# A change to a kernel

A Trainium2 kernel in raw Bass. Each change is traced through the code before it is run; then its result is given, and at the end why.

## The inputs

The reference program's inputs, by name, type and shape:

~~~text
x: float32 [32, 100, 256]
ctx_1024: float32 [32, 361, 256]
L0_xattn_Wq: float32 [256, 256]
L0_xattn_bq: float32 [256]
L0_xattn_Wkv: float32 [256, 512]
L0_xattn_bkv: float32 [512]
L0_ffn_centroids: float32 [8, 256]
L0_ffn_ln_g: float32 [8, 256]
L0_ffn_ln_b: float32 [8, 256]
L0_ffn_w1: float32 [8, 1024, 256]
L0_ffn_b1: float32 [8, 1024]
L0_ffn_w2: float32 [8, 256, 1024]
L0_ffn_b2: float32 [8, 256]
L1_xattn_Wq: float32 [256, 256]
L1_xattn_bq: float32 [256]
L1_xattn_Wk: float32 [256, 256]
L1_xattn_bk: float32 [256]
L1_xattn_Wv: float32 [256, 256]
L1_xattn_bv: float32 [256]
L1_xattn_Wo: float32 [256, 256]
L1_xattn_bo: float32 [256]
L1_xattn_g0: float32 [256]
L1_xattn_b0: float32 [256]
L1_xattn_g1: float32 [256]
L1_xattn_b1: float32 [256]
L1_ffn_Wg: float32 [8, 256]
L1_ffn_W1: float32 [8, 1024, 256]
L1_ffn_b1: float32 [8, 1024]
L1_ffn_Wo: float32 [256, 512]
L1_ffn_bo: float32 [256]
~~~

## The kernel

This version passes the check below. Parts that the changes do not touch are left out, as marked.

~~~python
from contextlib import ExitStack
import concourse.bass as bass
from concourse import mybir
ALU = mybir.AluOpType
ACT = mybir.ActivationFunctionType
F32 = mybir.dt.float32
BF16 = mybir.dt.bfloat16
F32R = mybir.dt.float32r
I32 = mybir.dt.int32
AX_X = mybir.AxisListType.X
NB, LQ, LK, D = 32, 100, 361, 256
DC = D // 128
LKP = LK + LK % 2
KTILES = [(0, 121), (121, 120), (241, 120)]
E = 8
# ... lines 16 to 26 left out
class Batch:
    def __init__(self, r, p, low):
        self.r, self.p, self.low = r, p, low
    def count(self, n, c=0):
        return self.r * (2 * n) + (self.p * n + c)
    @property
    def at(self):
        return self.r * 2 + self.p
    def plus(self, k):
        q = self.p + k
        return Batch(self.r + q // 2, q % 2, self.low + k)
def fixed(b):
    return Batch(b // 2, b % 2, b)
LOOP_FROM, LOOP_TO = 4, NB - 4
ROWS = 32
GROUPS = 128 // ROWS
def run_steps(engine, step):
    def peeled(t):
        step(fixed(t + 2).plus(-2), 0 <= t + 1 < NB, t + 2 < NB, 0 <= t < NB, 0 <= t - 1 < NB)
# ... lines 46 to 60 left out
        self.engine, self.sem, self.base, self.n = engine, sem, 0, 0
# ... lines 62 to 69 left out
def attention(nc, layer, t, env):
# ... lines 71 to 73 left out
    PER = DC * HT
# ... lines 75 to 77 left out
    NP = H // 2
# ... lines 79 to 81 left out
    LAG = 2 * layer
    RC = layer * DC
# ... lines 84 to 88 left out
    def head_at(pos):
        rows, chunk, m = place(pos)
        return (chunk * 128 + rows.start) // HD + m
    POS = {head_at(pos): pos for pos in range(H)}
    sems = []
    with ExitStack() as ctx:
        def sb(name, shape, dt=F32):
            return ctx.enter_context(nc.sbuf_tensor(tag + name, shape, dt))
# ... lines 97 to 101 left out
        bvb = sb("bvb", [LQ, D])
        ident = sb("ident", [128, 128])
        neg_ident = sb("neg_ident", [LQ, LQ], BF16)
        ones_bf = sb("ones_bf", [128, 128], BF16)
        if layer == 0:
            mask = sb("mask", [128, HT])
            mask_bf = sb("mask_bf", [128, HT], BF16)
        powers = sb("powers", [LQ, 2])
        ct = [sb(f"ct{p}", [128, DC, LKP]) for p in range(2)]
        ch = [sb(f"ch{p}", [128, DC, LKP], F32R) for p in range(2)]
# ... lines 112 to 118 stand in the diff
        QM = [sb(f"QM{p}", [128, DC, HT, LQ], F32R) for p in range(2)]
        QL = sb("QL", [128, DC, HT, LQ], F32R)
        KF = sb("KF", [128, DC, LKP])
        KT = [sb(f"KT{p}", [128, DC, LKP], F32R) for p in range(2)]
        KL = [sb(f"KL{p}", [128, DC, LKP], F32R) for p in range(2)]
        V = [sb(f"V{p}", [128, 3, H, VW]) for p in range(2)]
        mx = sb("mx", [LQ, H], BF16)
        mxr = sb("mxr", [LQ, DC, 128], BF16)
        mxT = sb("mxT", [128, DC, LQ], BF16)
        MXM = sb("MXM", [128, DC, HT, LQ], BF16) if layer == 0 else mxT[:].unsqueeze(2)
# ... lines 129 to 135 stand in the diff
        NL = 2 if layer == 0 else 4
        APPLIED = (0, 1) if layer == 0 else (0, 3)
        mv = [sb(f"mv{k}", [LQ, 2]) for k in range(NL)]
        ve = [sb(f"ve{k}", [LQ, 1]) for k in range(NL)]
        rstd = [sb(f"rstd{k}", [LQ, 2 if layer == 0 and k == 1 else 1]) for k in range(NL)]
        nmr = [sb(f"nmr{k}", [LQ, 1]) for k in range(NL)]
        if layer == 0:
            xp = sb("xp", [LQ, D])
            var2 = sb("var2", [LQ, 1])
            rstd2 = sb("rstd2", [LQ, 1])
        keep = sb("keep", [LQ, D])
        rows = sb("rows", [128, DC, E])
# ... lines 148 to 156 left out
        ST = ctx.enter_context(nc.psum_tensor(tag + "ST", [128, GROUPS, 512], F32))
        SM = ctx.enter_context(nc.psum_tensor(tag + "SM", [128, 2, 512], F32))
        M0 = ctx.enter_context(nc.psum_tensor(tag + "M0", [128, 512], F32))
        M1 = ctx.enter_context(nc.psum_tensor(tag + "M1", [128, 512], F32))
# ... lines 161 to 165 left out
        AFF = (RC + DC) * LQ
        loaded = sem("loaded")
        rest_loaded = sem("rest_loaded")
        xp_ready = sem("xp_ready")
# ... lines 170 to 175 left out
        xT_sb = sem("xT_sb")
# ... lines 177 to 221 left out
        oT_ps = sem("oT_ps")
        oT_sb = sem("oT_sb")
        wo_ps = sem("wo_ps")
        wo_used = sem("wo_used")
# ... lines 226 to 228 left out
        first = [(bq, t["bq"]), (bk, t["bk"]), (ident, t["ident"]), (wq, t["wq"]), (wv, t["wv"])]
        if layer == 0:
            first += [(mask, t["mask"])]
        rest = [(bvb, t["bv"].partition_broadcast(LQ)), (rows, t["rows"])]
# ... lines 233 to 237 left out
        REST_LOADED = 16 * len(rest)
        block = ctx.enter_context(nc.Block())
        @block.sync
        def _(sp):
            def load(b):
                if b.low >= 2:
                    sp.wait_ge(cl_ready, b.count(1, -1))
                sp.dma_start(ct[b.p][:], t["ctx"][bass.ds(b.at, 1)].rearrange("o p c k -> p (o c) k")
                             ).then_inc(ct_loaded[b.p], 16)
            def store(b):
                sp.wait_ge(keep_ready, b.count(1, 1))
                sp.dma_start(t["keep"][bass.ds(b.at * LQ, LQ), :], keep[:]).then_inc(keep_stored, 16)
                if layer == 1:
                    sp.wait_ge(x3_ready, b.count(1, 1))
                    sp.dma_start(t["x_rows"][bass.ds(b.at * LQ, LQ), :],
                                 X[0:LQ, bass.ds(b.at, 1), :].rearrange("q o d -> q (o d)")).then_inc(x_stored, 16)
# ... lines 254 to 256 left out
            load(fixed(0))
            for dst, src in first:
                sp.dma_start(dst[:], src).then_inc(loaded, 16)
            load(fixed(1))
            for dst, src in rest:
                sp.dma_start(dst[:], src).then_inc(rest_loaded, 16)
            if layer == 0:
                sp.dma_start(X[0:LQ, 4:NB], t["x"][4:NB].rearrange("b q d -> q b d")).then_inc(x_rest_loaded, 16)
            for b in range(2, AHEAD):
                load(fixed(b))
            with sp.Fori(0, E) as i:
                for p in range(2):
                    load(Batch(i, p, p).plus(AHEAD))
                    store(Batch(i, p, p))
                sp.dma_start(env["w1"][:, bass.ds(i, 1)].rearrange("p o c f -> p (o c f)"),
                             t["w1"][:, bass.ds(i, 1)].rearrange("p o c f -> p (o c f)")).then_inc(w1_loaded, 16)
            with sp.Fori(E, (NB - 6) // 2) as i:
                for p in range(2):
                    load(Batch(i, p, p).plus(AHEAD))
                    store(Batch(i, p, p))
            for b in range(NB - 6, NB):
                if b + AHEAD < NB:
                    load(fixed(b + AHEAD))
                store(fixed(b))
# ... lines 281 to 285 left out
        def _(pe):
# ... lines 287 to 291 left out
            def project_k(b, h):
# ... lines 293 to 296 left out
                summed(M1[:, 0:LKP], [(w(wkh), x(ch)), (w(wkh), x(cl)), (w(wkl), x(ch))]).then_inc(k_ps, 1)
# ... lines 298 to 303 left out
                return summed(M[0:n, c0:c0 + D], [(x(ch), w(wvh)), (x(ch), w(wvl)), (x(cl), w(wvh))])
            def first_k(b):
                pe.wait_ge(cl_ready, b.count(1, 1))
                project_k(b, 0)
            def front(b):
                pe.wait_ge(xh_ready, b.count(1, 1))
                if b.low == 1:
                    pe.wait_ge(v_evac, 2)
                    if layer == 1:
                        pe.wait_ge(qtok_ready, 1)
                for c in range(DC):
# ... lines 315 to 322 stand in the diff
                    for c in range(DC):
                        last = nc.tensor.matmul(M0[:, h * LQ:(h + 1) * LQ], wq[:, c, h * 128:(h + 1) * 128],
                                                xT[:, c, :], start=(c == 0), stop=(c == DC - 1))
                last.then_inc(q_ps, 1)
                pe.wait_ge(k_evac, b.count(2, 2))
                project_v(b, 1, M1, 0)
            def project_rest(b):
                project_v(b, 2, M1, D).then_inc(v_ps, 1)
            def project_first(b):
                pe.wait_ge(qf_ready, b.count(1, 1))
                last = project_v(b, 0, M0, 0)
                if layer == 1:
                    for c in range(DC):
                        last = nc.tensor.transpose(M0[0:LQ, D + c * 128:D + (c + 1) * 128], qf[:, c, :], ident[:])
                last.then_inc(v_ps, 1)
            def score_rows(b, j):
# ... lines 339 to 342 left out
                for half in range(2):
                    rows, chunk, m = place(half * NP + j)
                    last = nc.tensor.matmul(SM[0:LQ, half, 0:LKP], QM[b.p][rows, chunk, m, :], KT[b.p][rows, chunk, :],
                                            start=True, stop=True)
                last.then_inc(sm_ps, 1)
            def max_columns(b):
                pe.wait_ge(mxr_ready, b.count(1, 1))
                for c in range(DC):
                    last = nc.tensor.matmul(ST[:, 1, c * LQ:(c + 1) * LQ], mxr[:, c, :], neg_ident[:],
                                            start=True, stop=True)
                last.then_inc(mxT_ps, 1)
            def scores(b, s):
                k0, n = KTILES[s]
                if s == 0:
# ... lines 357 to 359 left out
                    if b.low >= 1:
                        pe.wait_ge(norm_read, b.count(1))
                if b.low >= 1 or s >= 1:
                    pe.wait_ge(exp_done, b.count(NS, s))
                for r in range(GROUPS):
                    rows = place(PER * r)[0]
                    nc.tensor.matmul(ST[0:n, r, 0:PER * LQ], ones_bf[rows, 0:n], MXM[rows, :, :, :],
                                     start=True, stop=False)
                for k, (K, Q) in enumerate(((KT[b.p], QM[b.p]), (KT[b.p], QL), (KL[b.p], QM[b.p]))):
                    for t in range(0, PER, HT):
                        for r in range(GROUPS):
                            rows, chunk, _ = place(PER * r + t)
                            last = nc.tensor.matmul(ST[0:n, r, t * LQ:(t + HT) * LQ], K[rows, chunk, k0:k0 + n],
                                                    Q[rows, chunk, :, :], start=False, stop=(k == 2 and t + HT == PER))
                last.then_inc(st_ps, 1)
            def values(b, kt):
                n = KTILES[kt][1]
                pe.wait_ge(exp_done, b.count(NS, kt + 1))
                for g in range(NG):
                    for j in range(HG):
                        h = g * HG + j
                        last = nc.tensor.matmul(M0[VW * j:VW * (j + 1), g * LQ:(g + 1) * LQ],
# ... lines 382 to 384 left out
            def out_transposes(b, out, routed):
                if out:
                    pe.wait_ge(o1_ready, b.count(1, 1))
                    for c in range(DC):
                        last = nc.tensor.transpose(M1[:, c * LQ:(c + 1) * LQ], o1[:, c * 128:(c + 1) * 128],
                                                   ident[0:LQ, 0:LQ])
                if routed:
                    src = keep if layer else xp
                    pe.wait_ge(xp_ready if layer == 0 else keep_ready, b.count(1, 1 - LAG))
                    for c in range(DC):
                        last = nc.tensor.transpose(M1[:, (RC + c) * LQ:(RC + c + 1) * LQ],
                                                   src[:, c * 128:(c + 1) * 128], ident[0:LQ, 0:LQ])
                last.then_inc(oT_ps, 1)
            def out_product(b, out, routed):
                if b.low == 0:
                    pe.wait_ge(rest_loaded, REST_LOADED)
                pe.wait_ge(oT_sb, b.count(1, 1))
                for c in range(DC):
                    if out:
                        last = nc.tensor.matmul(M1[0:LQ, 0:D], oT[:, c, :], wo[:, c, :],
                                                start=(c == 0), stop=(c == DC - 1))
                for c in range(DC):
                    if routed:
                        last = nc.tensor.matmul(M1[0:LQ, AFF:AFF + E], oT[:, RC + c, :], rows[:, c, :],
                                                start=(c == 0), stop=(c == DC - 1))
                last.then_inc(wo_ps, 1)
            def free_m0(nxt, fr):
                if fr:
                    pe.wait_ge(v_evac, nxt.count(2, 2))
                    if layer == 1:
# ... lines 415 to 421 stand in the diff
                nxt, nxt2, prev = b.plus(1), b.plus(2), b.plus(-1)
                def rows_of(*pairs):
# ... lines 424 to 435 stand in the diff
                if fr:
                    project_rest(nxt)
                    project_first(nxt)
                rows_of(*((1,), (0,))[layer])
                if back:
                    scores(b, 1)
                rows_of(*((2,), (1,))[layer])
                if back:
                    free_m0(nxt, fr)
                    values(b, 0)
                rows_of(*((3,), ())[layer])
# ... lines 447 to 460 stand in the diff
                rows_of(*((6,), (3,))[layer])
                if ahead:
                    start_k(nxt, nxt2, prev, tail)
                rows_of(*((7,), ())[layer])
                if back:
                    pe.wait_ge(avs_copied, b.count(1, 1))
                    for g in range(NG):
                        last = nc.tensor.transpose(ST[0:LQ, 0, g * 128:(g + 1) * 128], avs[:, g, :], ident[:])
                    last.then_inc(avt_ps, 1)
            pe.wait_ge(w_split, 2)
            first_k(fixed(0))
# ... lines 472 to 477 stand in the diff
                    out_transposes(fixed(b), False, True)
                    out_product(fixed(b), False, True)
        @block.scalar
        def _(act):
            def copy_k(b, h):
                act.wait_ge(kl_ready, b.count(1))
                act.wait_ge(k_ps, b.count(2, h + 1))
                nc.scalar.activation(KF[:, h, :], M1[:, 0:LKP], ACT.Identity, bias=bk[:, h:h + 1]
                                     ).then_inc(k_evac, 1)
            def split_k(b):
                act.wait_ge(k_evac, b.count(2, 2))
                if b.low >= 2:
                    act.wait_ge(st_ps, b.count(NS, -NS))
                nc.scalar.activation(KT[b.p][:], KF[:], ACT.Copy).then_inc(kt_ready, 1)
                act.wait_ge(qf_ready, b.count(1, 1))
                if layer == 0:
                    nc.scalar.activation(q_hi[:], qf[:], ACT.Copy).then_inc(q_hi_ready, 1)
                else:
                    nc.scalar.activation(QM[b.p][:, :, 0, :], qf[:], ACT.Copy).then_inc(qm_ready, 1)
            def high_context(b):
                act.wait_ge(ct_loaded[b.p], b.r * 16 + 16)
                if b.low >= 2:
                    act.wait_ge(v_ps, b.count(2, -2))
                nc.scalar.activation(ch[b.p][:], ct[b.p][:], ACT.Copy).then_inc(ch_ready, 1)
            def copy_v(b, kt, M, c0):
                n = KTILES[kt][1]
                return nc.scalar.activation(V[b.p][0:n, kt, :, 0:HD],
                                            M[0:n, c0:c0 + D].rearrange("p (h d) -> p h d", h=H), ACT.Copy)
            def xrow(b):
                return X[0:LQ, bass.ds(b.at, 1), :].rearrange("q o d -> q (o d)")
            def normed(out, k, b, src):
                act.wait_ge(nmr_ready[k], b.count(1, 1))
                return nc.scalar.activation(out, src, ACT.Identity, bias=nmr[k][:], scale=rstd[k][:, 0:1])
# ... lines 511 to 513 left out
            def attended_rows(b):
                act.wait_ge(oT_ps, b.count(1))
                act.wait_ge(x_done, b.count(1))
                normed(xp[:], 1, b, xrow(b)).then_inc(xp_ready, 1)
            def kept(b):
                if layer == 0:
                    act.wait_ge(xp_ready, b.count(1, 1))
                    act.wait_ge(rstd2_ready, b.count(1, 1))
                    act.wait_ge(keep_stored, b.count(16))
                    nc.scalar.activation(keep[:], xp[:], ACT.Copy, scale=rstd2[:]).then_inc(keep_ready, 1)
                    return
                act.wait_ge(keep_stored, b.count(16))
                if b.low >= 1:
                    act.wait_ge(oT_ps, b.count(1, 2))
                normed(keep[:], 3, b, xrow(b)).then_inc(keep_ready, 1)
# ... lines 529 to 536 stand in the diff
                act.wait_ge(ql_ready, b.count(1))
                for h in range(DC):
                    last = nc.scalar.activation(qf[:, h, :], M0[:, h * LQ:(h + 1) * LQ], ACT.Identity,
                                                bias=bq[:, h:h + 1])
                last.then_inc(qf_ready, 1)
                split_k(b)
            def values_out(b):
                if b.low >= 2:
                    act.wait_ge(av_ps, b.count(1, -1))
                act.wait_ge(v_ps, b.count(2, 1))
                copy_v(b, 1, M1, 0)
                copy_v(b, 2, M1, D).then_inc(v_evac, 1)
                act.wait_ge(v_ps, b.count(2, 2))
                copy_v(b, 0, M0, 0).then_inc(v_evac, 1)
                if layer == 1:
                    if b.low >= 2:
                        act.wait_ge(qtok_used, b.count(1, -1))
                    nc.scalar.activation(qtok[b.p][:], M0[0:LQ, D:2 * D], ACT.Copy).then_inc(qtok_ready, 1)
            def copy_out(b, c0, c1):
                act.wait_ge(oT_ps, b.count(1, 1))
                act.wait_ge(wo_ps, b.count(1))
                nc.scalar.activation(oT[:, c0:c1, :], M1[:, c0 * LQ:c1 * LQ].rearrange("p (c q) -> p c q", q=LQ),
                                     ACT.Copy).then_inc(oT_sb, 1)
            def max_columns(b):
                act.wait_ge(mxT_ps, b.count(1, 1))
                if layer == 0:
                    act.wait_ge(mxm_ready, b.count(1))
                elif b.low >= 1:
                    act.wait_ge(st_ps, b.count(NS))
                nc.scalar.activation(mxT[:], ST[:, 1, 0:DC * LQ].rearrange("p (c q) -> p c q", c=DC), ACT.Copy
                                     ).then_inc(mxT_ready if layer == 0 else mxm_ready, 1)
# ... lines 568 to 573 stand in the diff
                    copy_k(b.plus(1), 1)
                if back:
                    max_columns(b)
                if fr:
                    projected(b.plus(1))
                if back:
                    act.wait_ge(av_ps, b.count(1))
                for s in range(NS):
                    if back:
                        n = KTILES[s][1]
                        act.wait_ge(st_ps, b.count(NS, s + 1))
                        nc.scalar.activation(Pr[0:n, s, :].rearrange("p (r q) -> p r q", r=GROUPS),
                                             ST[0:n, :, 0:PER * LQ], ACT.Exp, scale=SCALE).then_inc(exp_done, 1)
                    if fr and s == 0:
# ... lines 588 to 594 stand in the diff
                        kept(b.plus(-1))
                    if ahead and s == 2:
                        input_rows(b.plus(2))
                if back:
                    act.wait_ge(av_ps, b.count(1, 1))
                    act.wait_ge(avt_ps, b.count(1))
                    nc.scalar.activation(avs[:], M0[:, 0:NG * LQ].rearrange("p (g q) -> p g q", g=NG), ACT.Copy
                                         ).then_inc(avs_copied, 1)
                if ahead:
                    copy_k(b.plus(2), 0)
                if layer == 1 and tail and b.plus(-2).low >= 0:
                    kept(b.plus(-2))
            act.wait_ge(loaded, FIRST_LOADED)
            act.wait_ge(wk_loaded, 16)
            nc.scalar.activation(wkh[:], wk, ACT.Copy).then_inc(w_high, 1)
            nc.scalar.activation(wvh[:], wv, ACT.Copy).then_inc(w_high, 1)
            high_context(fixed(0))
            act.wait_ge(pads_set, 4)
# ... lines 613 to 618 stand in the diff
                copy_out(fixed(NB + 1), DC, 2 * DC)
        @block.gpsimd
        def _(pool):
            def wait_apart():
                pool.sem_inc(pool_turns, 1)
            def power(k, b):
                pool.wait_ge(var_ready[k], b.count(1, 1))
                if k in APPLIED:
                    pool.wait_ge(xh_ready if k == 0 else keep_ready, b.count(1))
                n = rstd[k].shape[1]
# ... lines 629 to 641 left out
            def xrow(b):
                return X[0:LQ, bass.ds(b.at, 1), :].rearrange("q o d -> q (o d)")
            def value_bias(b):
                if b.low == 0:
                    pool.wait_ge(rest_loaded, REST_LOADED)
# ... lines 647 to 654 left out
            def attended_twice(b):
                pool.wait_ge(xp_ready, b.count(1, 1))
                wait_apart()
                nc.gpsimd.tensor_tensor(xrow(b), xrow(b), xp[:], ALU.add).then_inc(x_done, 1)
            def query_bias(b):
                if b.low == 0:
                    pool.wait_ge(rest_loaded, REST_LOADED)
# ... lines 662 to 667 left out
            def gather_rows(b):
                if b.low >= 2:
                    pool.wait_ge(x2_done, b.count(1, -1))
                wait_apart()
                nc.gpsimd.tensor_copy(gidx[b.p][:], env["slots"][:, bass.ds(b.at, 1)]).then_inc(gidx_ready, 1)
            def gather(b):
                pool.wait_ge(gidx_ready, b.count(1, 1))
                wait_apart()
                nc.gpsimd.indirect_dma_start(yg[b.p][:], None, t["ys"], bass.IndirectOffsetOnAxis(gidx[b.p][:], 0)
                                             ).then_inc(yg_loaded[b.p], 16)
            def low_parts(b):
                pool.wait_ge(kt_ready, b.count(1, 1))
                if b.low >= 2:
# ... lines 681 to 687 left out
            def low_context(b):
                pool.wait_ge(ch_ready, b.count(1, 1))
                if b.low >= 2:
                    pool.wait_ge(v_ps, b.count(2, -2))
                nc.gpsimd.tensor_tensor(cl[b.p][:], ct[b.p][:], ch[b.p][:], ALU.subtract).then_inc(cl_ready, 1)
            def masked_low(b):
                if b.low >= 1:
# ... lines 695 to 704 left out
            def masked_max(b):
                pool.wait_ge(mxT_ready, b.count(1, 1))
                if b.low >= 1:
# ... lines 708 to 711 left out
            def residual1(b):
                row = X[0:LQ, bass.ds(b.at, 1), :].rearrange("q o d -> q (o d)")
                pool.wait_ge(o3_ready, b.count(1, 1))
                nc.gpsimd.tensor_tensor(row, row, o3[:], ALU.add).then_inc(x3_ready, 1)
            def step(b, fr, ahead, back, tail):
                nxt, nxt2, prev, prev2 = b.plus(1), b.plus(2), b.plus(-1), b.plus(-2)
                ends = layer == 1 and tail and prev2.low >= 0
                if back and layer == 0:
# ... lines 720 to 722 left out
                if tail and layer == 0:
                    attended(prev)
                if tail and layer == 0:
                    power(1, prev)
                if tail and layer == 1:
                    power(1, prev)
                if fr:
                    low_parts(nxt)
                if ahead and layer == 1:
                    if tail:
                        pool.wait_ge(o1_ready, prev.count(1, 1))
# ... lines 734 to 740 left out
                if tail and layer == 0:
                    attended_twice(prev)
                if ahead and layer == 1 and nxt2.low + 1 < NB:
                    gather_rows(nxt2.plus(1))
# ... lines 745 to 752 left out
                if ahead and layer == 1 and nxt2.low + 1 < NB:
                    gather(nxt2.plus(1))
                if back and layer == 1:
                    queries_added(b)
            if layer == 1:
                for b in range(2):
                    gather_rows(fixed(b))
                    gather(fixed(b))
# ... lines 761 to 771 left out
            nc.gpsimd.tensor_scalar(neg_ident[:], ident[0:LQ, 0:LQ], -1.0 / HD, 0.0, ALU.mult, ALU.add
                                    ).then_inc(pads_set, 1)
            pool.wait_ge(pads_set, 4)
            low_context(fixed(0))
            power(0, fixed(0))
            run_steps(pool, step)
            if layer == 1:
                power(2, fixed(NB - 1))
                residual1(fixed(NB - 1))
                power(3, fixed(NB - 1))
        @block.vector
        def _(dve):
# ... lines 784 to 787 left out
            def norm_stats(k, b, src):
                moments(src)
                variance(k, b)
            def moments(src):
                wait_apart()
                link.counted(V_.bn_stats(st[:], src))
# ... lines 794 to 802 left out
            def xrow(b):
                return X[0:LQ, bass.ds(b.at, 1), :].rearrange("q o d -> q (o d)")
            def input_stats(b):
                if layer == 1:
                    dve.wait_ge(yg_loaded[b.p], b.r * 16 + 16)
                    V_.scalar_tensor_tensor(xrow(b), yg[b.p][:], env["alpha"][:, bass.ds(b.at, 1)], xrow(b),
# ... lines 809 to 811 left out
            def masked_queries(b):
                dve.wait_ge(qf_ready, b.count(1, 1))
                if b.low >= 2:
# ... lines 815 to 825 left out
            def repeat_max(b):
                dve.wait_ge(max_done, b.count(NP, NP))
                dve.wait_ge(mxT_ps, b.count(1))
                for c in range(DC):
                    heads = mx[:].rearrange("q (r c m) -> q c r m", r=GROUPS, c=DC)[:, c]
                    out = mxr[:, c, :].rearrange("q (r m d) -> q r m d", r=GROUPS, d=HD)
                    last = V_.tensor_copy(out, heads.unsqueeze(3).to_broadcast([LQ, GROUPS, HT, HD]))
                last.then_inc(mxr_ready, 1)
            def normalise(b):
# ... lines 835 to 837 left out
                mm = ST[0:LQ, 0, :].rearrange("q (h w) -> q h w", h=H)
# ... lines 839 to 841 left out
            def residual(b):
                if layer == 0:
                    if b.low == 0:
# ... lines 845 to 847 left out
                if b.low == 0:
                    dve.wait_ge(rest_loaded, REST_LOADED)
# ... lines 850 to 852 left out
            def scaled(out, k, src, gain):
                return V_.scalar_tensor_tensor(out, src, mv[k][:, 0:1], gain, ALU.subtract, ALU.mult)
            def shifted(out, k, shift):
                return V_.scalar_tensor_tensor(out, out, rstd[k][:], shift, ALU.mult, ALU.add)
            def tail1a(b):
                dve.wait_ge(oT_ps, b.count(1))
                dve.wait_ge(wo_used, b.count(1))
                link(scaled(o1[:], 1, o[:], g0b[:]))
            def tail1c(b):
                rstd_of(1, b)
                shifted(o1[:], 1, b0b[:]).then_inc(o1_ready, 1)
                dve.wait_ge(o1_ready, b.count(1, 1))
            def take_product(b, out, routed):
                dve.wait_ge(wo_ps, b.count(1, 1))
# ... lines 867 to 875 stand in the diff
                link(V_.scalar_tensor_tensor(o2[:], o2[:], 0.0, o1[:], ALU.max, ALU.add))
                norm_stats(2, b, o2[:])
                dve.wait_ge(x3_ready, b.count(1))
                link(scaled(o3[:], 2, o2[:], g1b[:]))
            def end1(b, part):
                if part == 0:
                    rstd_of(2, b)
                    shifted(o3[:], 2, b1b[:]).then_inc(o3_ready, 1)
                else:
                    dve.wait_ge(x3_ready, b.count(1, 1))
                    norm_stats(3, b, xrow(b))
            def step0(b, fr, ahead, back, tail):
                nxt, nxt2, prev = b.plus(1), b.plus(2), b.plus(-1)
# ... lines 889 to 898 stand in the diff
                    if ahead and j == 1:
                        moments(xrow(nxt2))
                    if ahead and j == 2:
                        variance(0, nxt2)
                if fr:
                    repeat_max(nxt)
                if back:
                    normalise(b)
            def step1(b, fr, ahead, back, tail):
                nxt, nxt2, prev, prev2 = b.plus(1), b.plus(2), b.plus(-1), b.plus(-2)
                ends = tail and prev2.low >= 0
                if tail:
                    residual(prev)
                    residual_stats(prev)
                for j in range(NP):
                    if fr:
                        maxima(nxt, j)
                    if tail and j == 0:
                        tail1a(prev)
                        tail1c(prev)
# ... lines 919 to 922 left out
                    if tail and j == 2:
                        take_product(prev, True, prev.low >= 2)
# ... lines 925 to 928 left out
                if back:
                    normalise(b)
                if tail:
                    tail1b(prev)
            step = (step0, step1)[layer]
            dve.wait_ge(loaded, FIRST_LOADED)
            dve.wait_ge(w_high, 2)
            V_.tensor_tensor(wkl[:], wk, wkh[:], ALU.subtract).then_inc(w_split, 1)
            V_.tensor_tensor(wvl[:], wv, wvh[:], ALU.subtract).then_inc(w_split, 1)
            if layer == 0:
# ... lines 939 to 944 stand in the diff
                take_product(fixed(NB), False, True)
                take_product(fixed(NB + 1), False, True)
    end_stage(nc, sems)
def run_dve(dve, step, link, own, per):
    def peeled(t):
        step(fixed(t + 2).plus(-2), 0 <= t + 1 < NB, t + 2 < NB, 0 <= t < NB, 0 <= t - 1 < NB)
    for t in range(-1, LOOP_FROM):
        peeled(t)
    with dve.Fori(LOOP_FROM // 2, LOOP_TO // 2) as i:
        link.sem, link.base, link.n = own[1], (i - LOOP_FROM // 2) * per, 0
# ... lines 955 to 961 left out
def routing(nc, layer, t, env):
# ... lines 963 to 966 left out
    with ExitStack() as ctx:
        def sb(name, shape, dt=F32):
            return ctx.enter_context(nc.sbuf_tensor(tag + name, shape, dt))
        def sem(name):
            return stage_semaphore(nc, sems, tag + name)
        before = sb("before", [LQ, LQ])
# ... lines 973 to 1003 left out
        if layer == 1:
            ident = sb("ident", [128, 128])
# ... lines 1006 to 1021 left out
        consts = [(before, t["before"]), (pref, t["pref"]), (starts, t["starts"]), (tile_no, t["tile_no"]),
                  (row_no, t["row_no"]), (seq_no, t["seq_no"]), (tok_no, t["tok_no"])]
        if layer == 1:
            consts += [(ident, t["ident"])]
        block = ctx.enter_context(nc.Block())
        AFF = env["aff"]
        @block.sync
        def _(sp):
            for dst, src in consts:
                sp.dma_start(dst[:], src).then_inc(loaded, 16)
            for dst, src in env["second"]:
                sp.dma_start(dst, src).then_inc(env["second_loaded"], 16)
# ... lines 1034 to 1043 left out
        def _(act):
# ... lines 1045 to 1047 left out
            else:
                nc.scalar.activation(pr[:], w[:], ACT.Exp).then_inc(act_done, 1)
                act.wait_ge(flat_ps, 1)
                nc.scalar.activation(by_seq[:].rearrange("b k q -> b (k q)"), PS[0:NB, 3, 0:4 * LQ], ACT.Copy
                                     ).then_inc(by_seq_ready, 1)
        @block.tensor
        def _(pe):
# ... lines 1055 to 1059 left out
            for k in range(layer + 1):
                pe.wait_ge(slots_ready, k + 1)
                if k == 1:
                    pe.wait_ge(flat_ready, 4)
                    for a in range(4):
                        last = nc.tensor.transpose(PS[0:NB, 3, a * LQ:(a + 1) * LQ], by_token[:, a, :],
                                                   ident[0:LQ, 0:LQ])
# ... lines 1067 to 1073 left out
        def _(dve):
# ... lines 1075 to 1080 left out
            def first_max(k, src):
                link(V_.tensor_reduce(top[:], src, AX_X, ALU.max))
                link(V_.tensor_tensor(w[:], src, over_e(top), ALU.is_equal))
# ... lines 1084 to 1089 left out
            if layer == 0:
                first_max(0, AFF[:])
                V_.tensor_copy(top[:], top[:]).then_inc(act_ready, 1)
                V_.tensor_copy(MM[:], M[0][:]).then_inc(mask_ready, 1)
            else:
                link(V_.tensor_reduce(top[:], AFF[:], AX_X, ALU.max))
                V_.tensor_tensor(w[:], AFF[:], over_e(top), ALU.subtract).then_inc(act_ready, 1)
# ... lines 1097 to 1164 left out
def expert_tiles(nc, t, env):
# ... lines 1166 to 1170 left out
    with ExitStack() as ctx:
        def sb(name, shape, dt=F32):
            return ctx.enter_context(nc.sbuf_tensor(tag + name, shape, dt))
# ... lines 1174 to 1176 left out
        ident = sb("ident", [128, 128])
# ... lines 1178 to 1184 left out
        xT = sb("xT", [128, DC, 128])
# ... lines 1186 to 1206 left out
        small = [(ident, t["ident"]), (lng, t["lng"]), (lnb, t["lnb"]), (b1, t["b1"]),
# ... lines 1208 to 1210 left out
        def _(sp):
            for dst, src in small:
                sp.dma_start(dst[:], src).then_inc(small_loaded, 16)
            def store(j, p, r):
                sp.wait_ge(y_ready, j + 1)
                sp.dma_start(t["ys"][bass.ds(j * 128, 128), :], y[p][:]).then_inc(y_stored[p], 16)
# ... lines 1217 to 1224 left out
        def _(pool):
            def gather(j, first):
# ... lines 1227 to 1229 left out
                nc.gpsimd.tensor_copy(gidx[:], env["toks"][:, bass.ds(j, 1)]).then_inc(idx_ready, 1)
                pool.wait_ge(idx_ready, j + 1)
                pool.sem_inc(turns, 1)
                nc.gpsimd.indirect_dma_start(xs[:], None, t["keep"], bass.IndirectOffsetOnAxis(gidx[:], 0)
# ... lines 1234 to 1237 left out
        def expert_of(engine, j):
            return engine.value_load(env["tile_e"][0:1, bass.ds(j, 1)], min_val=0, max_val=E - 1)
        @block.tensor
        def _(pe):
            def rows(j, first):
# ... lines 1243 to 1245 left out
                for c in range(DC):
                    last = nc.tensor.transpose(PX[:, c * 128:(c + 1) * 128], xs[:, c * 128:(c + 1) * 128], ident[:])
                last.then_inc(x_ps, 1)
            def up(j, first):
# ... lines 1250 to 1253 left out
                for h in range(2):
                    for c in range(DC):
                        rhs = w1[:, bass.ds(e, 1), c, h * 512:(h + 1) * 512].rearrange("p o f -> p (o f)")
                        last = nc.tensor.matmul(PH[:, h, :], xT[:, c, :], rhs, start=(c == 0), stop=(c == DC - 1))
                last.then_inc(h_ps, 1)
            def turn(j, first):
# ... lines 1260 to 1263 left out
                for g in range(G):
                    last = nc.tensor.transpose(PT[:, g // 4, g % 4, :], hs[:, g * 128:(g + 1) * 128], ident[:])
                last.then_inc(hT_ps, 1)
            def down(j, first):
# ... lines 1268 to 1272 left out
                for g in range(G):
                    rhs = w2[:, bass.ds(e, 1), g, :].rearrange("p o f -> p (o f)")
# ... lines 1275 to 1277 left out
            rows(0, True)
            up(0, True)
            rows(1, False)
            turn(0, True)
            up(1, False)
            rows(2, False)
            pe.wait_ge(env["second_loaded"], SECOND)
            down(0, True)
            with pe.Fori(1, NT - 2) as j:
                turn(j, False)
                up(j + 1, False)
                rows(j + 2, False)
# ... lines 1290 to 1296 left out
        def _(act):
            def tile(j, first):
# ... lines 1299 to 1301 left out
                nc.scalar.activation(hs[:, 0:512], PH[:, 0, :], ACT.Copy)
                nc.scalar.activation(hs[:, 512:F], PH[:, 1, :], ACT.Copy).then_inc(h_ready, 1)
# ... lines 1304 to 1307 left out
                for g in range(4):
                    a = nc.scalar.activation(hT[:, g, :], PT[:, 0, g, :], ACT.Relu,
                                             bias=b1[:, bass.ds(e * FC + g, 1)])
# ... lines 1311 to 1316 left out
        def _(dve):
            V_ = nc.vector
            def columns(j, first):
# ... lines 1320 to 1323 left out
                for c in range(DC):
                    a = V_.tensor_scalar(xT[:, c, :], PX[:, c * 128:(c + 1) * 128],
                                         lng[:, bass.ds(e * DC + c, 1)], lnb[:, bass.ds(e * DC + c, 1)],
                                         ALU.mult, ALU.add)
                a.then_inc(xT_ready, 1)
            def hidden(j, first):
# ... lines 1330 to 1333 left out
                for g in range(4, G):
                    a = V_.tensor_scalar(hT[:, g, :], PT[:, 1, g - 4, :], b1[:, bass.ds(e * FC + g, 1)], 0.0,
                                         ALU.add, ALU.max)
                a.then_inc(hT_dve, 1)
            def finish(j, p, r, low):
                e = expert_of(dve, j)
                dve.wait_ge(y_ps, j + 1)
                if low >= 2:
                    dve.wait_ge(y_stored[p], r * 16)
                row = b2[:, bass.ds(e, 1), :].rearrange("p o f -> p (o f)")
# ... lines 1344 to 1365 left out
def gated_tiles(nc, t, env):
# ... lines 1367 to 1369 left out
    RING = 4
    tag = "g1_"
    sems = []
    with ExitStack() as ctx:
        def sb(name, shape, dt=F32):
            return ctx.enter_context(nc.sbuf_tensor(tag + name, shape, dt))
# ... lines 1376 to 1378 left out
        ident = sb("ident", [128, 128])
# ... lines 1380 to 1385 left out
        xT = [sb(f"xT{p}", [128, DC, 128]) for p in range(2)]
# ... lines 1387 to 1389 left out
        GR = [sb(f"GR{p}", [128, 2, GH]) for p in range(RING)]
# ... lines 1391 to 1421 left out
        small = [(ident, t["ident"]), (wo, t["wo"]), (b2, t["b2"].partition_broadcast(128))]
        SMALL = 16 * len(small)
        block = ctx.enter_context(nc.Block())
        def expert_of(engine, j):
            return engine.value_load(env["tile_e"][0:1, bass.ds(j, 1)], min_val=0, max_val=E - 1)
        @block.sync
        def _(sp):
            def store(j, p):
                sp.wait_ge(h_ready, j + 1)
                sp.dma_start(t["gated"][bass.ds(j * 128, 128), :], hs[p][:]).then_inc(g_stored[p], 16)
            for dst, src in small:
                sp.dma_start(dst[:], src).then_inc(small_loaded, 16)
# ... lines 1434 to 1445 left out
        def _(pool):
            def gather(j, p, first):
# ... lines 1448 to 1450 left out
                nc.gpsimd.tensor_copy(gidx[p][:], env["toks"][:, bass.ds(j, 1)]).then_inc(gidx_ready, 1)
                pool.wait_ge(gidx_ready, j + 1)
                pool.sem_inc(turns, 1)
                nc.gpsimd.indirect_dma_start(xs[p][:], None, t["keep"], bass.IndirectOffsetOnAxis(gidx[p][:], 0)
                                             ).then_inc(rows_loaded[p], 16)
            def pair_of_rows(b):
                if b >= RING:
                    pool.wait_ge(comb_ready, b - RING + 1)
                for k in range(2):
                    nc.gpsimd.indirect_dma_start(GR[b % RING][:, k], None, t["gated"],
                                                 bass.IndirectOffsetOnAxis(where[:, k, b:b + 1], 0)
# ... lines 1462 to 1475 left out
        def _(pe):
            def rows(j, p, r, first):
# ... lines 1478 to 1480 left out
                for c in range(DC):
                    last = nc.tensor.transpose(PX[:, c * 128:(c + 1) * 128], xs[p][:, c * 128:(c + 1) * 128], ident[:])
                last.then_inc(x_ps, 1)
            def up(j, e, p, low):
                pe.wait_ge(xT_ready, j + 1)
                if low >= 2:
                    pe.wait_ge(h_read, j - 1)
                for h in (1, 0):
                    for c in range(DC):
                        rhs = w1[:, bass.ds(e, 1), c, h * 512:(h + 1) * 512].rearrange("p o f -> p (o f)")
                        last = nc.tensor.matmul(PH[:, p, h, :], xT[p][:, c, :], rhs, start=(c == 0), stop=(c == DC - 1))
                last.then_inc(h_ps, 1)
            pe.wait_ge(small_loaded, SMALL)
            rows(0, 0, 0, True)
            for j in range(DEEP):
                e = expert_of(pe, j)
                rows(j + 1, (j + 1) % DEEP, (j + 1) // DEEP, False)
                up(j, e, j % 2, j)
            with pe.Fori(1, (NT - 1) // DEEP) as i:
                for p in range(DEEP):
                    e = expert_of(pe, i * DEEP + p)
                    rows(i * DEEP + (p + 1), (p + 1) % DEEP, i + (p + 1) // DEEP, False)
                    up(i * DEEP + p, e, p % 2, 2)
            for j in range((NT - 1) // DEEP * DEEP, NT):
                e = expert_of(pe, j)
                if j + 1 < NT:
                    rows(j + 1, (j + 1) % DEEP, (j + 1) // DEEP, False)
                up(j, e, j % 2, 2)
            def turn(b):
# ... lines 1510 to 1512 left out
                for g in range(G):
                    last = nc.tensor.transpose(PT[:, g * 128:(g + 1) * 128], comb[b % 2][:, g * 128:(g + 1) * 128],
                                               ident[:])
# ... lines 1516 to 1530 left out
        def _(act):
# ... lines 1532 to 1539 left out
            for b in range(FLAT):
# ... lines 1541 to 1543 left out
                nc.scalar.activation(gT[b % 2][:].rearrange("p g q -> p (g q)"), PT[:], ACT.Copy).then_inc(gT_sb, 1)
        @block.vector
        def _(dve):
            V_ = nc.vector
            def columns(j, p, first):
# ... lines 1549 to 1551 left out
                V_.tensor_copy(xT[p][:].rearrange("p c q -> p (c q)"), PX[:, 0:D]).then_inc(xT_ready, 1)
            def biased(j, p, first):
                e = expert_of(dve, j)
                bias = b1[:, bass.ds(e, 1), :].rearrange("p o f -> p (o f)")
# ... lines 1556 to 1566 left out
            def shifted(b):
                row = X[:, bass.ds(b, 1), :].rearrange("q o d -> q (o d)")
                dve.sem_inc(dve_turns, 1)
                V_.scalar_tensor_tensor(row, b2[:], ssum[:, bass.ds(b, 1)], row, ALU.mult, ALU.add)
            def tile(j, p, r, low, last, b):
                biased(j, p, low == 0)
                if not last:
                    columns(j + 2, p, False)
                gated(j, p, r, low < 2)
# ... lines 1576 to 1596 left out
            def combine(b):
                rows = GR[b % RING]
# ... lines 1599 to 1601 left out
                V_.tensor_scalar(part[:], rows[:, 1, :], env["flat"][:, 3, b:b + 1], None, ALU.mult
# ... lines 1603 to 1606 left out
                V_.scalar_tensor_tensor(comb[b % 2][:], rows[:, 0, :], env["flat"][:, 2, b:b + 1], part[:],
# ... lines 1608 to 1620 left out
def program(nc, t):
    t["keep"] = nc.dram_tensor("keep_rows", (TOK, D), F32, kind="Internal").ap()
# ... lines 1623 to 1626 left out
    with ExitStack() as ctx:
        def sb(name, shape, dt=F32):
            return ctx.enter_context(nc.sbuf_tensor(name, shape, dt))
# ... lines 1630 to 1637 left out
        env = {"pool_turns": pool_turns, "X": X, "aff": affs, "alpha": alpha, "flat": flat,
               "slots": slots, "toks": toks, "tile_e": tile_e}
        env["w1"] = sb("w1", [128, E, DC, F])
        consts = {n: t[n] for n in ("ident", "before", "pref", "starts", "tile_no", "row_no", "seq_no", "tok_no")}
        for layer in range(2):
# ... lines 1643 to 1649 left out
            with ExitStack() as inner:
# ... lines 1651 to 1657 left out
                env["second_loaded"] = inner.enter_context(nc.semaphore(f"second_loaded{layer}"))
# ... lines 1659 to 1665 left out
def constants():
# ... lines 1667 to 1669 left out
    rows = np.ones((128, 1), np.float32)
    return {
        "ident": np.eye(128, dtype=np.float32),
        "before": (q[:, None] < q[None, :]).astype(np.float32),
        "pref": rows * (E - np.arange(E, dtype=np.float32)),
        "starts": rows * (128 * np.arange(NTMAX, dtype=np.float32)),
        "tile_no": rows * np.arange(NTMAX, dtype=np.float32),
        "row_no": rows[0:LQ] * np.arange(128, dtype=np.float32),
        "seq_no": rows[0:LQ] * np.arange(NB, dtype=np.float32),
# ... lines 1679 to 1723 left out
~~~

## The check

Each version is built for the chip and then run in the instruction-level simulator with its race detector on. The run must end, and the outputs must be finite and agree with the reference within bounds. A version can fail by a data race, a semaphore race, a deadlock, NaN or inf, wrong values, a read of memory that it has not written, or a refusal by the build. The simulator fills memory that was never written with NaN and refuses most reads of bytes that still belong to an earlier tile. The race detector takes semaphore waits and drains, with what follows from them, as order. Queue order serves between TensorE's matmuls and transposes, except in the row-tile case below; on another engine it does not order a compute instruction's write after an earlier compute instruction's read, whatever the distance. It also counts as data races, when nothing orders them, two engines on one PSUM bank and 32-partition quadrant, reads included; two matmuls from different row tiles of one tiling mode into one bank and quadrant; and two Pool instructions in which different Q7 cores both read or both write the same 16 partitions, the cores being counted from each operand's start partition. A wait on an engine's compute instruction covers its earlier compute instructions. Most reads of SBUF or PSUM bytes last written under another tensor's name are refused, padding included.

## Change 1, to the kernel above

~~~diff
--- before.py
+++ after.py
@@ -112,7 +112,8 @@
         cl = [sb(f"cl{p}", [128, DC, LKP], F32R) for p in range(2)]
         wkh, wkl, wvh, wvl = (sb(n, [128, DC, D], F32R) for n in ("wkh", "wkl", "wvh", "wvl"))
         xh = sb("xh", [LQ, D])
-        xT = sb("xT", [128, DC, LQ])
+        xoT = sb("xoT", [128, (2 - layer) * DC, LQ])
+        xT = xoT[:, 0:DC, :]
         qf = sb("qf", [128, DC, LQ])
         if layer == 0:
             q_hi = sb("q_hi", [128, DC, LQ], F32R)
@@ -129,7 +130,7 @@
         Pr = sb("Pr", [128, 3, H * LQ])
         wk, wv = (Pr[:, k, 0:DC * D].rearrange("p (c d) -> p c d", c=DC) for k in range(2))
         avs = sb("avs", [128, NG, LQ])
-        oT = avs
+        oT = avs if layer else xoT[:, DC:2 * DC, :]
         rs = sb("rs", [LQ, H])
         o = sb("o", [LQ, D])
         st = sb("st", [LQ, 6])
@@ -315,8 +316,28 @@
                     last = nc.tensor.transpose(M0[:, c * LQ:(c + 1) * LQ], xh[:, c * 128:(c + 1) * 128],
                                                ident[0:LQ, 0:LQ])
                 last.then_inc(xT_ps, 1)
+                if layer == 0 and b.low >= 3:
+                    attended_columns(b.plus(-3))
                 pe.wait_ge(k_evac, b.count(2, 1))
                 project_k(b, 1)
+            def attended_columns(b):
+                pe.wait_ge(xp_ready, b.count(1, 1))
+                for c in range(DC):
+                    last = nc.tensor.transpose(M0[:, (DC + c) * LQ:(DC + c + 1) * LQ], xp[:, c * 128:(c + 1) * 128],
+                                               ident[0:LQ, 0:LQ])
+                last.then_inc(oT_ps, 1)
+            def affinities(b):
+                if b.low == 0:
+                    pe.wait_ge(rest_loaded, REST_LOADED)
+                if b.low < NB - 3:
+                    pe.wait_ge(xT_sb, b.plus(3).count(1, 1))
+                else:
+                    pe.wait_ge(oT_sb, b.low - (NB - 4))
+                pe.wait_ge(wo_used, b.count(1))
+                for c in range(DC):
+                    last = nc.tensor.matmul(M0[0:LQ, 2 * DC * LQ:2 * DC * LQ + E], oT[:, c, :], rows[:, c, :],
+                                            start=(c == 0), stop=(c == DC - 1))
+                last.then_inc(wo_ps, 1)
             def project(b):
                 pe.wait_ge(xT_sb, b.count(1, 1))
                 for h in range(DC):
@@ -415,7 +436,7 @@
                         pe.wait_ge(qtok_ready, nxt.count(1, 1))
             def start_k(nxt, nxt2, prev, tail):
                 pe.wait_ge(v_evac, nxt.count(2, 1))
-                if tail:
+                if tail and layer == 1:
                     pe.wait_ge(wo_used, prev.count(1, 1))
                 first_k(nxt2)
             def step(b, fr, ahead, back, tail):
@@ -424,12 +445,17 @@
                     if fr:
                         for j in pairs:
                             score_rows(nxt, j)
+                late = layer == 0 and tail and b.plus(-2).low >= 0
                 if fr:
                     front(nxt)
+                elif late:
+                    attended_columns(b.plus(-2))
                 if back:
                     max_columns(b)
                 if fr:
                     project(nxt)
+                if late:
+                    affinities(b.plus(-2))
                 if back:
                     scores(b, 0)
                 rows_of(*((0,), ())[layer])
@@ -447,14 +473,14 @@
                 if back:
                     scores(b, 2)
                 rows_of(*((4,), (2,))[layer])
-                if tail:
+                if tail and layer == 1:
                     if fr:
                         pe.wait_ge(v_evac, nxt.count(2, 1))
                     out_transposes(prev, layer == 1, prev.low >= LAG)
                 if back:
                     values(b, 1)
                 rows_of(*((5,), ())[layer])
-                if tail:
+                if tail and layer == 1:
                     out_product(prev, layer == 1, prev.low >= LAG)
                 if back:
                     values(b, 2).then_inc(av_ps, 1)
@@ -472,6 +498,9 @@
             pe.wait_ge(loaded, FIRST_LOADED)
             pe.wait_ge(pads_set, 4)
             run_steps(pe, step)
+            if layer == 0:
+                attended_columns(fixed(NB - 1))
+                affinities(fixed(NB - 1))
             if layer == 1:
                 for b in (NB, NB + 1):
                     pe.wait_ge(wo_used, b)
@@ -529,8 +558,16 @@
             def front(b):
                 act.wait_ge(v_ps, b.count(2))
                 act.wait_ge(xT_ps, b.count(1, 1))
-                nc.scalar.activation(xT[:], M0[:, 0:DC * LQ].rearrange("p (c q) -> p c q", c=DC), ACT.Copy
+                n = DC
+                if layer == 0 and b.low >= 3:
+                    act.wait_ge(oT_ps, b.plus(-3).count(1, 1))
+                    n = 2 * DC
+                nc.scalar.activation(xoT[:, 0:n, :], M0[:, 0:n * LQ].rearrange("p (c q) -> p c q", c=n), ACT.Copy
                                      ).then_inc(xT_sb, 1)
+            def attended_columns(b):
+                act.wait_ge(oT_ps, b.count(1, 1))
+                nc.scalar.activation(oT[:], M0[:, DC * LQ:2 * DC * LQ].rearrange("p (c q) -> p c q", c=DC), ACT.Copy
+                                     ).then_inc(oT_sb, 1)
             def projected(b):
                 act.wait_ge(q_ps, b.count(1, 1))
                 act.wait_ge(qm_ready, b.count(1))
@@ -568,6 +605,8 @@
             def step(b, fr, ahead, back, tail):
                 if fr:
                     front(b.plus(1))
+                elif tail and layer == 0:
+                    attended_columns(b.plus(-2))
                 if ahead:
                     high_context(b.plus(2))
                 if fr:
@@ -588,7 +627,7 @@
                         values_out(b.plus(1))
                     if tail and layer == 0 and s == 1:
                         attended_rows(b.plus(-1))
-                    if tail and s == 2:
+                    if tail and layer == 1 and s == 2:
                         prev = b.plus(-1)
                         copy_out(prev, 0, RC + DC if prev.low >= LAG else DC)
                     if tail and layer == 0 and s == 2:
@@ -613,6 +652,8 @@
             copy_k(fixed(0), 0)
             input_rows(fixed(0))
             run_steps(act, step)
+            if layer == 0:
+                attended_columns(fixed(NB - 1))
             if layer == 1:
                 copy_out(fixed(NB), DC, 2 * DC)
                 kept(fixed(NB - 1))
@@ -867,9 +908,9 @@
                 if out:
                     last = V_.tensor_tensor(o2[:], M1[0:LQ, 0:D], bob[:], ALU.add)
                 if routed:
+                    src = M1[0:LQ, AFF:AFF + E] if layer else M0[0:LQ, 2 * DC * LQ:2 * DC * LQ + E]
                     last = V_.tensor_copy(
-                        env["aff"][:, bass.ds(b.plus(-LAG).at, 1), :].rearrange("q o e -> q (o e)"),
-                        M1[0:LQ, AFF:AFF + E])
+                        env["aff"][:, bass.ds(b.plus(-LAG).at, 1), :].rearrange("q o e -> q (o e)"), src)
                 last.then_inc(wo_used, 1)
             def tail1b(b):
                 dve.wait_ge(wo_used, b.count(1, 1))
@@ -889,10 +930,10 @@
                 if fr:
                     masked_queries(nxt)
                 for j in range(NP):
-                    if tail and j == 6:
-                        take_product(prev, False, True)
                     if fr:
                         maxima(nxt, j)
+                    if tail and j == 3 and b.plus(-2).low >= 0:
+                        take_product(b.plus(-2), False, True)
                     if tail and j == 0:
                         residual(prev)
                         residual_stats(prev)
@@ -939,6 +980,8 @@
                 dve.wait_ge(x_loaded, 16)
             input_stats(fixed(0))
             run_dve(dve, step, link, dve_own, OWN_PER_ROUND[layer])
+            if layer == 0:
+                take_product(fixed(NB - 1), False, True)
             if layer == 1:
                 end1(fixed(NB - 1), 0)
                 end1(fixed(NB - 1), 1)
~~~

### Trace

**Step 1. Hunks in order.**
- Buffers: layer 0 gets `xoT` [128, 4, LQ], and layer 1 gets [128, 2, LQ]. `xT` is its first `DC` chunks, the lower half in layer 0. Layer 0's `oT` becomes the upper half instead of `avs`.
- PE `front`: for `b.low >= 3`, `attended_columns(b.plus(-3))` transposes `xp` into M0 columns 200:400 and increments `oT_ps`.
- PE `affinities`: waits on `xT_sb` or `oT_sb` and on `wo_used`, writes M0[0:100, 400:408], increments `wo_ps`.
- `start_k`: the `wo_used` wait stays for layer 1 only.
- PE `step`: `late` adds the transposes in front and the product after `project(nxt)`. The old M1 path is layer 1 only.
- PE end: one extra pair for batch 31.
- ACT `front`: copies 200 or 400 columns of M0. A separate `attended_columns` increments `oT_sb`. `copy_out` is layer 1 only.
- DVE: `take_product` reads M0 in layer 0 and moves to after `maxima(nxt, 3)`, for `b.plus(-2)`. One extra call follows the loop.

**Step 2. Shapes and names.** `M0` is [128, 512] F32, which is 2048 bytes per partition: exactly one bank. The columns used are 0:200, 200:400 and 400:408, so they fit. `oT[:, c, :]` in layer 0 has c = 0, 1 of a two-chunk view. The layer 1 `oT` is still `avs` and keeps indices up to RC + c = 3. The first read of the upper half follows an ACT write of 2·DC chunks under the same tensor `xoT`. The operands are legal: PE reads SBUF and writes PSUM, and ACT and DVE read PSUM.

**Step 3. Do the counts of the new chain close?** In step b=2, nxt=3, so `front(3)` calls `attended_columns(0)`, which waits `xp_ready >= 1`. ACT produced that in step 1 through `attended_rows(0)`, which waits `oT_ps >= 0`. In step 2 ACT reaches `front(3)`, waits `xT_ps >= 4` and `oT_ps >= 1`, and both come from PE's `front(3)`. `affinities(0)` waits `xT_sb >= 4`, met by that copy. In a middle step b=10, `attended_columns(8)` waits `xp_ready >= 9`, given in step 9, and `attended_rows(9)` in step 10 waits `oT_ps >= 9`, given by the transposes of batch 8. No cycle appears.

**Step 4. The tail.** Step 31 has `fr` false: PE runs `attended_columns(29)` and ACT copies it, so `oT_sb` is 1. `affinities(29)` waits 29 - 28 = 1. Step 32 handles batch 30 with value 2, and the code after the loop handles batch 31 with value 3. DVE takes batch 29 in step 31, 30 in step 32 and 31 last. `wo_used` waits of `b.count(1)` match those trips. The counts close.

**Step 5. M0 during the front.** PE writes 0:200, then 200:400. ACT waits for both `xT_ps` and `oT_ps` before the single copy, so ACT does not read the bank while the second pair of transposes writes. In the next write, `project(nxt)` waits `xT_sb` first. This part is ordered, and the `oT_ps` wait in ACT's `front` closes it.

**Step 6. M0 after `project`: who reads it when `affinities` writes it?** In step b=2 PE issues, in order:
- `project(3)`: writes M0[:, 0:200], `last.then_inc(q_ps, 1)`; then `pe.wait_ge(k_evac, b.count(2, 2))` = 8; then `project_v(b, 1, M1, 0)`.
- `affinities(0)`: waits `rest_loaded`, `xT_sb >= 4`, `wo_used >= 0`; writes M0[0:100, 400:408].

ACT in the same step issues `front(3)`, `high_context(4)`, `copy_k(3, 1)`, `max_columns(2)`, then `projected(3)`. The last waits `q_ps >= 4` and reads `M0[:, h * LQ:(h + 1) * LQ]` into `qf`, incrementing `qf_ready`.

The `k_evac` value 8 comes from `copy_k(3, 1)`, which sits before `projected(3)` on ACT. The `xT_sb` value 4 comes from `front(3)`, earlier still. The `wo_used` value is already met. None of these makes PE wait for the two reads of M0. In the other direction ACT waits for `q_ps`, which the product before `affinities` raises, so ACT does not wait for `affinities` either. `wo_ps` is waited on only by DVE on this path.

The Trainium skill's PSUM page says a collision is counted per bank and 32-partition quadrant, whatever the columns. Partitions 0 to 99 and 0 to 127 share all four quadrants. Disjoint columns do not help. The body of `project_v` is partly left out, but the printed `project_first` takes `qf_ready` explicitly before writing M0, and it comes after `affinities`. No printed line orders the pair.

**Step 7. Does it repeat?** In b=10 PE waits `k_evac` 24, `xT_sb` 12, `wo_used` 8. The last comes from DVE's take of batch 7 in step 9. ACT's read of M0 for batch 11 is again later than every one of these. The pair stays unordered for each step with `fr` and `late`.

**Step 8. DVE's read of M0.** `take_product(b-2)` runs after `maxima(nxt, 3)`. Maxima 3 needs the score rows issued after `values(b, 0)`, so PE's work up to there is earlier. PE then issues `scores(b, 2)`, row 4 and `values(b, 1)`, which writes M0 again. `values` waits only `exp_done >= b.count(3, 2)`, an ACT count. Any wait in the score rows for maxima 3 would be met before `take_product` starts, since it follows `maxima` on DVE; the exact waits at lines 339 to 342 are left out. The take's `wo_used` increment is waited on only by the next `affinities`. So this read has no printed line placing it before `values(b, 1)`: a second unordered pair on the bank.

**Step 9. Other removals.** `start_k` loses `wo_used` in layer 0. That wait protected M1 from DVE's read there, and DVE no longer reads M1 in layer 0. The `avs` buffer loses its `oT` role in layer 0, so the old reuse disappears. `o2` and the layer 1 tail keep their waits and M1 source. Nothing fails there.

**Step 10. Weighing.** The counts and tail close, and the numbers should come out right if timing is kind, because the columns are disjoint and the `start` flag clears bits rather than data. The fault met first is in layer 0, step b=2: the `affinities` matmul writes M0 while ACT's `projected` may be reading the same bank and quadrants, with no wait in either direction. The DVE read against `values(b, 1)` comes later in that step. The forecast is a data race reported as a PSUM bank conflict.

Verdict before the run: it fails with a data race (chance of passing: 4 in 100).

### Result

The version failed with a data race.

~~~text
PsumBankConflict: PSUM bank conflict (core 0): Activation READ(a0_M0) and the earlier PE WRITE(a0_M0) both use PSUM bank 6, partitions 0-31, and nothing orders them: the earlier instruction is PE instruction #462 and engine Activation is only synchronized with PE instructions through #454.
Prior Instruction I-752 :  PE Matmult out=[dt.float32@a0_M0_set+400:[[512, 100], [1, 8]]] in=[dt.float32@a0_rows_set+8:[[16, 128], [1, 8]], dt.float32@a0_xoT_set+300:[[400, 128], [1, 100]]] start_tensor_calc=False stop_tensor_calc=True tile_size=(128, 128) tile_position=(0, 0)  update:S[a0_wo_ps]++1
Current Instruction I-2715 : ACT Activation wait:S[a0_ql_ready]>=3 out=[dt.float32@a0_qf_set:[[200, 128], [1, 100]]] in=[dt.float32@a0_M0_set:[[512, 128], [1, 100]], dt.float32@a0_bq_set:[[2, 128], [1, 1]], 1, 0] func=ActivationFunctionType.Identity 
~~~

## Trying a fix

Step 6 found it: PE #462 is affinities(0), writing M0 columns 400:408, and the Activation is projected(3), with PE covered through #454. The product needs qf_ready first. Step 8's DVE read needs v_evac before it and wo_used before values; the last attended_columns also needs wo_used.

~~~diff
--- before.py
+++ after.py
@@ -323,4 +323,5 @@
             def attended_columns(b):
                 pe.wait_ge(xp_ready, b.count(1, 1))
+                pe.wait_ge(wo_used, b.count(1))
                 for c in range(DC):
                     last = nc.tensor.transpose(M0[:, (DC + c) * LQ:(DC + c + 1) * LQ], xp[:, c * 128:(c + 1) * 128],
@@ -331,5 +332,5 @@
                     pe.wait_ge(rest_loaded, REST_LOADED)
                 if b.low < NB - 3:
-                    pe.wait_ge(xT_sb, b.plus(3).count(1, 1))
+                    pe.wait_ge(qf_ready, b.plus(3).count(1, 1))
                 else:
                     pe.wait_ge(oT_sb, b.low - (NB - 4))
@@ -455,6 +456,4 @@
                 if fr:
                     project(nxt)
-                if late:
-                    affinities(b.plus(-2))
                 if back:
                     scores(b, 0)
@@ -462,4 +461,7 @@
                 if fr:
                     project_rest(nxt)
+                if late:
+                    affinities(b.plus(-2))
+                if fr:
                     project_first(nxt)
                 rows_of(*((1,), (0,))[layer])
@@ -469,4 +471,6 @@
                 if back:
                     free_m0(nxt, fr)
+                    if late:
+                        pe.wait_ge(wo_used, b.plus(-2).count(1, 1))
                     values(b, 0)
                 rows_of(*((3,), ())[layer])
@@ -933,5 +937,7 @@
                     if fr:
                         maxima(nxt, j)
-                    if tail and j == 3 and b.plus(-2).low >= 0:
+                    if tail and j == 2 and b.plus(-2).low >= 0:
+                        if fr:
+                            dve.wait_ge(v_evac, nxt.count(2, 2))
                         take_product(b.plus(-2), False, True)
                     if tail and j == 0:
~~~

M0 now passes from ACT's query read to the product and project_first, then ACT's value read, DVE's take and values(b, 0). The take moves to j == 2, whose score rows precede values; at j == 3 the new wait would deadlock. The last transposes wait for the previous take. Columns 400:408 likely survive the writes between. Left-out waits inside the maxima and score rows are the remaining risk, and it looks small. Chance of passing: 84 in 100.

The patched version passed the check.

The run confirms that the patched order passes the check; it was not run on a chip. The patch cures the fault and keeps the product in M0, giving up some freedom: `values(b, 0)` now waits for DVE's take, which waits for ACT's value copies. The `wo_used` wait left in `affinities` repeats an earlier one. By the printed lines, a `qf_ready` wait at the old place would also order the reported pair, but not DVE's read; it was not run. No hunk was tested alone. The forecast's deadlock at `j == 3` rests partly on left-out waits.

## Why change 1 failed

The deciding rule, in the check's text and in the PSUM page of the Trainium skill, counts by bank and 32-partition quadrant, so disjoint columns do not help. Before the change the product went to M1, and the next printed writer of M0, `project_first`, took `qf_ready` first. A chip would be harmed where the two overlap: the PSUM page gives a `PSUM_COLLISION` error and wrong data for colliding reads.

The trace in hindsight. Steps 6 and 7 decided it, and the run bears out the pair and the direction. Step 8's second pair was not reported, since the check stopped at the first conflict. The patched version orders it: the take follows `v_evac`, and `wo_used` is waited on before `values(b, 0)`.

Step 4 counts the trips of the tail but does not ask what orders the last transposes, of batch 31, after DVE's take of batch 30. The added `wo_used` wait in `attended_columns` supplies that. The passing run agrees with steps 3 and 4 that the counts close, though with the waits as patched.

To carry over. When a small matmul output is placed in spare columns of a PSUM bank, list every other engine's reads and writes of that bank × quadrant. For each, find waits that place it wholly before the matmul or wholly after it; a wait on the events that merely enabled the access is not enough. Then do the same for the read of the new output against every other engine's access of the bank × quadrant.
